# A change to a kernel

A Trainium2 kernel in raw Bass. Each change is traced through the code before it is run; then its result is given, and at the end why.

## The inputs

The reference program's inputs, by name, type and shape:

~~~text
x: float32 [3125, 256]
src: int32 [100000]
dst: int32 [100000]
edge_type_8: int32 [100000]
edge_weight: float32 [100000]
node_vec: float32 [3125]
L0_gnn_W1: float32 [256, 128]
L0_gnn_b1: float32 [128]
L0_gnn_W2: float32 [128, 64]
L0_gnn_b2: float32 [64]
L0_gnn_W3: float32 [64, 128]
L0_gnn_b3: float32 [128]
L0_gnn_W4: float32 [128, 256]
L0_gnn_b4: float32 [256]
L1_gnn_gat_w: float32 [256, 256]
L1_gnn_gat_a_src: float32 [4, 64]
L1_gnn_gat_a_tgt: float32 [4, 64]
L1_gnn_gat_b: float32 [256]
L1_gnn_ln_local_g: float32 [256]
L1_gnn_ln_local_b: float32 [256]
L1_gnn_ln_global_g: float32 [256]
L1_gnn_ln_global_b: float32 [256]
L1_gnn_ln2_g: float32 [256]
L1_gnn_ln2_b: float32 [256]
L1_gnn_in_proj_w: float32 [512, 256]
L1_gnn_conv_w: float32 [256, 4]
L1_gnn_conv_b: float32 [256]
L1_gnn_x_proj_w: float32 [48, 256]
L1_gnn_dt_proj_w: float32 [256, 16]
L1_gnn_dt_proj_b: float32 [256]
L1_gnn_A_log: float32 [256, 16]
L1_gnn_D_param: float32 [256]
L1_gnn_out_proj_w: float32 [256, 256]
L1_gnn_wl: float32 [256, 256]
L1_gnn_wg: float32 [256, 256]
L1_gnn_ff1_w: float32 [512, 256]
L1_gnn_ff1_b: float32 [512]
L1_gnn_ff2_w: float32 [256, 512]
L1_gnn_ff2_b: float32 [256]
L2_gnn_weights: float32 [3, 8, 256, 256]
L2_gnn_roots: float32 [3, 256, 256]
L2_gnn_biases: float32 [3, 256]
L3_gnn_W: float32 [256, 128]
L3_gnn_attn_l: float32 [2, 64]
L3_gnn_attn_r: float32 [2, 64]
L3_gnn_gat_bias: float32 [128]
L3_gnn_lin_W: float32 [128, 256]
L3_gnn_lin_b: float32 [256]
~~~

## The kernel

This version passes the check below. Parts that the changes do not touch are left out, as marked.

~~~python
from contextlib import ExitStack
import concourse.bass as bass
from concourse import mybir
F32, BF16, F16, I32 = mybir.dt.float32, mybir.dt.bfloat16, mybir.dt.float16, mybir.dt.int32
ALU, ACT, AX = mybir.AluOpType, mybir.ActivationFunctionType, mybir.AxisListType
P = 128
N = 3125
D = 256
T = -(-N // P)
NP = T * P
E = 100000
C = -(-E // P)
# ... lines 13 to 15 left out
HALF = NP // 2
REL = 8
BANK = 512
BANKS = [(b, min(b + BANK, NP)) for b in range(0, NP, BANK)]
NEG = -2.0 ** 100
EPS = 1e-5
J = 800
# ... lines 23 to 59 left out
    def sb(self, name, shape, dt=F32):
        return self.ctx.enter_context(self.nc.sbuf_tensor(f"{self.name}_{name}", shape, dt))
    def ps(self, name, shape, dt=F32):
        return self.ctx.enter_context(self.nc.psum_tensor(f"{self.name}_{name}", shape, dt))
    def sem(self, name):
        return self.ctx.enter_context(self.nc.semaphore(f"{self.name}_{name}"))
    def sems(self, *names):
        return [self.sem(n) for n in names]
# ... lines 68 to 102 left out
def edge_tables(nc, g, src, dst, kind):
    full = E // P
    tail = E - full * P
    R = CT - 1
    H = NG // 2
    W = CT * P
    with Phase(nc, "edge") as ph:
# ... lines 110 to 116 left out
        row = ph.sb("row", [H, 2, W])
# ... lines 118 to 279 left out
    first, count, shared, after = (eng.snap(r) for r in table)
# ... lines 281 to 285 left out
def adjacency(nc, g):
    with Phase(nc, "adj") as ph:
# ... lines 288 to 297 left out
        acc = [ph.ps(f"acc{k}", [P, BANK]) for k in range(4)]
# ... lines 299 to 479 left out
        self.s_st = ph.sem("st")
# ... lines 481 to 486 left out
def first_counts(nc, g, firsts):
    whole, below = firsts.whole, firsts.below
    with Phase(nc, "cnt") as ph:
# ... lines 490 to 495 left out
        acc = [ph.ps(f"acc{k}", [P, BANK]) for k in range(4)]
# ... lines 497 to 604 left out
class Weights:
    def __init__(self, nc, name, ph, g, loads, turns=()):
# ... lines 607 to 620 left out
        for to, a in self.loads:
# ... lines 622 to 632 left out
    def copy(self, act):
        for b, (n, o, no, k, ni) in enumerate(self.blocks):
            act.wait_ge(self.s_t, b + 1)
            self.nc.scalar.copy(self.turns[n][1][0:ni, k // P, o:o + no], self.tp[b % 2][0:ni, 0:no]).then_inc(self.s_c, 1)
def project(nc, name, g, x, weights, width, store, scale=None, extra=None, ones_at=None):
# ... lines 638 to 726 left out
def aggregate(nc, name, g, F, y, out, beside=None, y_dram=None):
    U = 5
    W = 3 * F
    with Phase(nc, name) as ph:
# ... lines 731 to 734 left out
        acc = [ph.ps(f"acc{u}", [P, BANK]) for u in range(U)]
        s_in = ph.sems(*(f"in{u}" for u in range(U)))
        s_free = ph.sems(*(f"free{u}" for u in range(U)))
        s_y, s_split, s_sum, s_out, s_v = ph.sems("y", "split", "sum", "out", "v")
        part = lambda k: split[:, :, k * F:(k + 1) * F]
# ... lines 740 to 796 left out
class Norm:
# ... lines 798 to 801 left out
        self.s_var, self.s_std, self.s_rec, self.s_out = ph.sems(*(f"{name}_{n}" for n in ("var", "std", "rec", "out")))
    def dve(self, nc, dve, v, x, gain=None, shift=None, before=None, done=None):
# ... lines 804 to 819 left out
        def finish(k):
            a, b = GROUPS[k]
            dve.wait_ge(self.s_out, b)
            if gain is not None:
                along = lambda r: r[:, :].unsqueeze(1).to_broadcast([P, b - a, D])
                v(nc.vector.tensor_tensor(x[:, a:b, :], x[:, a:b, :], along(gain), ALU.mult))
                v(nc.vector.tensor_tensor(x[:, a:b, :], x[:, a:b, :], along(shift), ALU.add))
            if done is not None:
                dve.sem_inc(done, 1)
# ... lines 829 to 836 left out
    def act(self, nc, act, x, before=None):
        for k in range(len(GROUPS) + 1):
# ... lines 839 to 844 left out
            if k:
                act.wait_ge(self.s_rec, k)
                for t in range(*GROUPS[k - 1]):
                    nc.scalar.activation(x[:, t, :], x[:, t, :], ACT.Identity, bias=self.less[:, t:t + 1],
                                         scale=self.std[:, t:t + 1]).then_inc(self.s_out, 1)
def nodes(a):
    return a.rearrange("(t p) f -> p t f", p=P)
def row(a):
    return a.partition_broadcast(P)
def load_x(nc, g, x, x_dram, firsts):
    with Phase(nc, "loadx") as ph:
# ... lines 856 to 862 left out
        s_ld, s_low, s_ind, s_sum, s_lst, s_h = ph.sems("ld", "low", "ind", "sum", "lst", "h")
# ... lines 864 to 914 left out
def gcn_tensors(top):
    F = 64
    return (top.sb("w12", [P, 2, F]), top.sb("w34", [F + 1, D]), top.sb("b1w2", [P, F]), top.sb("b2r", [P, F]),
            top.sb("b4r", [P, D]))
def gcn_weights(nc, g, ready, firsts, W1, b1, W2, b2, W3, b3, W4, b4):
    F = 64
    w12, w34, b1w2, b2r, b4r = ready
    with Phase(nc, "gcnw") as ph:
# ... lines 923 to 935 left out
        def _(sp):
            for to, a in ((w1[:, :, :], W1.rearrange("(k p) n -> p k n", p=P)), (w2[:, :], W2), (w3b[0:F, :], W3),
                          (w3b[F:F + 1, :], b3.rearrange("(o n) -> o n", o=1)), (w4[:, :], W4),
                          (b1c[:, :], b1.rearrange("(n o) -> n o", o=1)), (b2r[:, :], row(b2)), (b4r[:, :], row(b4))):
                sp.dma_start(to, a).then_inc(s_in, 16)
# ... lines 941 to 944 left out
        def _(pe):
# ... lines 946 to 948 left out
            nc.tensor.transpose(tp[:, D:D + F + 1], w3b[:, :], g.ident[0:F + 1, 0:F + 1]).then_inc(s_t, 1)
# ... lines 950 to 965 left out
def gcn_stack(nc, g, x_dram, ranking, early, top, w12, w34, b1w2, b2r, b4r, x_out):
    F = 64
    y_dram = nc.dram_tensor("gcn_y", (NP, F), F32).ap()
    project(nc, "gcnp", g, x_dram, w12, F, lambda t, out: [(y_dram[bass.ds(t * P, P), :], out[:, :])], scale=g.dinv)
    with Phase(nc, "gcns") as st:
# ... lines 971 to 1007 left out
        with Phase(nc, "gcno") as ph:
# ... lines 1009 to 1014 left out
            s_in, s_v, s_a, s_t, s_c, s_m, s_r, s_o, s_st = ph.sems("in", "v", "a", "t", "c", "m", "r", "o", "st")
# ... lines 1016 to 1045 left out
            def _(act):
                def before(group):
                    low = GROUPS[group + 1][0] if 0 < group < len(GROUPS) - 1 else 0 if group == 0 else T
                    high = GROUPS[min(group + 1, len(GROUPS) - 1)][1]
                    for k, pr in enumerate(pairs):
                        if low <= pr[0] < high:
                            act.wait_ge(s_t, k + 1)
                            nc.scalar.copy(turned[k % 2][:, 0:len(pr) * P], tp[k % 2][:, 0:len(pr) * P]).then_inc(s_c, 1)
# ... lines 1054 to 1072 left out
class Ranking:
# ... lines 1074 to 1078 left out
        self.before = ph.sb("before", [P, NP], BF16)
# ... lines 1080 to 1084 left out
    def keys(self):
        nc, g, key = self.nc, self.g, self.key
        whole = N // P
        with Phase(nc, "rankk") as ph:
# ... lines 1089 to 1093 left out
            s_in, s_k, s_st, s_kc, s_io, s_t, s_z = ph.sems("in", "k", "st", "kc", "io", "t", "z")
            block = ph.block()
            @block.gpsimd
            def _(pool):
                nc.gpsimd.iota(owni[:, :], [[P, T]], base=-HALF, channel_multiplier=1).then_inc(s_io, 1)
            @block.sync
            def _(sp):
# ... lines 1101 to 1107 left out
                sp.dma_start(key[:, :], row(key_dram.rearrange("o n -> (o n)"))).then_inc(s_kc, 16)
                sp.wait_ge(s_kc, 16)
            @block.tensor
            def _(pe):
                nc.tensor.transpose(tp[0:T, 0:P], g.outdeg[:, :], g.ident[:, :]).then_inc(s_t, 1)
                pe.wait_ge(s_k, 1)
                nc.tensor.transpose(tp[:, P:P + T], krow[:, :], g.ident[0:T, 0:T]).then_inc(s_t, 1)
# ... lines 1115 to 1124 left out
    def part(self, n):
        nc, key = self.nc, self.key
        start, end = n * T // 4, (n + 1) * T // 4
        def work(dve):
            v = Tick(self.s_v[n], dve)
            with dve.Fori(0, end - start, 1) as i:
                v.loop(i, 3)
                at = bass.ds(i + start, 1)
# ... lines 1133 to 1141 left out
def score_rows(nc, name, g, H, extra, row_dram, col0=0):
    W = extra.shape[2]
    half = [(0, 13), (13, T)]
    with Phase(nc, name) as ph:
        rows = [ph.sb(f"rows{k}", [13 * W, P]) for k in range(2)]
        tp = [ph.ps(f"tp{k}", [13 * W, P]) for k in range(2)]
        s_t, s_c, s_st = ph.sems("t", "c", "st")
        block = ph.block()
        @block.tensor
        def _(pe):
            for k, (a, b) in enumerate(half):
                nc.tensor.transpose(tp[k][0:(b - a) * W, :], extra[:, a:b, :].rearrange("p t c -> p (t c)"), g.ident[:, :]).then_inc(s_t, 1)
# ... lines 1154 to 1165 left out
def attention(nc, name, g, H, pr_dram, scores, agg_dram, by_target, floor=None, side=None):
    with Phase(nc, name) as top:
# ... lines 1168 to 1172 left out
        with Phase(nc, f"{name}m") as ph:
# ... lines 1174 to 1178 left out
            s_used, s_v, s_x = ph.sems("used", "v", "x")
            s_row = ph.sems(*(f"row{h}" for h in range(H)))
# ... lines 1181 to 1188 left out
            def _(sp):
                for h in range(H):
                    if h < 2:
                        sp.dma_start(gone[h][:, :], g.absent[h * P:(h + 1) * P, :]).then_inc(s_in[h], 16)
                    sp.dma_start(srow[:, h, :], row(rows_dram[h, :])).then_inc(s_row[h], 16)
# ... lines 1194 to 1204 left out
            def _(dve):
                dve.sem_inc(s_used, 2)
                def step(t, i, u):
# ... lines 1208 to 1215 left out
                    last.then_inc(s_x, 1)
                    dve.wait_ge(s_x, t + 1)
# ... lines 1218 to 1241 left out
        U = 5
        HP = H // 2
        NB = NJ * HP
        with Phase(nc, f"{name}x") as ph:
# ... lines 1246 to 1258 left out
            acc = [[ph.ps(f"acc{k}_{h}", [65, 2, BANK]) for h in range(2)] for k in range(2)]
            s_row, s_v, s_ready = ph.sems("row", "v", "ready")
            s_part = ph.sems(*(f"part{j}" for j in range(NJ if by_target else HP)))
            s_in = ph.sems(*(f"in{u}" for u in range(U)))
            s_z, s_bent, s_e, s_w, s_used, s_sum, s_out, s_st = ph.sems("z", "bent", "e", "w", "used", "sum", "out", "st")
            s_mp, s_low = ph.sems("mp", "low")
            R = T // U
# ... lines 1266 to 1281 left out
            def _(sp):
# ... lines 1283 to 1285 left out
                if by_target:
                    for j in range(NJ):
                        at = slice(j * J, (j + 1) * J)
                        for h in range(H):
                            sp.dma_start(t1[:, h, at], row(rows_dram[H + h, at])).then_inc(s_part[j], 16)
                            sp.dma_start(t2[:, h, at], row(m_dram[h, at])).then_inc(s_part[j], 16)
                else:
                    for h in range(2):
                        sp.dma_start(t1[:, h, :], row(rows_dram[H + h, :])).then_inc(s_part[0], 16)
                    sp.wait_ge(s_mp, 16)
                    for k in range(2):
                        sp.dma_start(allp[:, k, :], row(m_dram[k:k + 1, 0:P].rearrange("o p -> (o p)"))).then_inc(s_row, 16)
# ... lines 1298 to 1309 left out
            def _(dve):
                v = Tick(s_v, dve)
                if by_target:
                    for j in range(NJ):
                        at = slice(j * J, (j + 1) * J)
# ... lines 1315 to 1333 left out
                def scores_of(i, k, s, q, u):
                    dve.wait_ge(s_used, q + 1)
                    c, hp = columns(dve, i, k)
                    for h in range(1 if u in bend else 2):
                        to, row_h, s_h = w[u][:, h, :], t1[:, 2 * hp + h, bass.ds(c, J)], s08[:, bass.ds(s, 1), 2 * hp + h]
# ... lines 1339 to 1374 left out
            def _(act):
                if not by_target:
                    act.wait_ge(s_low, 1)
                    nc.scalar.activation(floor[:, :, :], floor[:, :, :], ACT.Exp).then_inc(s_low, 1)
                    act.wait_ge(s_low, 2)
                    nc.scalar.activation(floor[:, :, :], floor[:, :, :], ACT.Copy, scale=1e-16).then_inc(s_low, 1)
                act.wait_ge(s_ready, 1)
                if not by_target:
                    for h in range(2, H):
                        act.dma_start(t1[:, h, :], row(rows_dram[H + h, :])).then_inc(s_part[1], 16)
# ... lines 1385 to 1402 left out
                def end(i, k):
# ... lines 1404 to 1408 left out
                    last.then_inc(s_out, 1)
                    act.wait_ge(s_out, b + 3)
                    act.sem_inc(g.waited, 1)
                    at, hp = columns(act, i, k)
# ... lines 1413 to 1434 left out
            def _(pe):
                pe.sem_inc(s_used, U)
                pe.sem_inc(s_out, 2)
                halves = [(h, a) for h in range(2) for a in range(2)]
                def targets(i, k):
# ... lines 1440 to 1446 left out
                    pe.wait_ge(s_out, 2 * i + k + 1)
# ... lines 1448 to 1457 left out
def heads_to_nodes(nc, name, g, H, agg_dram, out, floor=None):
    with Phase(nc, name) as ph:
        part = [ph.sb(f"part{u}", [65, H, P]) for u in range(2)]
# ... lines 1461 to 1471 left out
        def _(sp):
            def step(t, i, u):
# ... lines 1474 to 1477 left out
                sp.dma_start(part[u][:, :, :], agg_dram[:, :, bass.ds(a, P)].rearrange("h c n -> c h n")).then_inc(s_in[u], 16)
            turns(sp, step)
        @block.tensor
        def _(pe):
            pe.sem_inc(s_t, 2)
            pe.sem_inc(s_o, 1)
            def step(t, i, u):
                pe.wait_ge(s_in[u], (i + 1) * 16)
                pe.wait_ge(s_o, t)
                for h in range(H):
                    last = nc.tensor.transpose(tp[u][:, h * 65:(h + 1) * 65], part[u][:, h, :], g.ident[0:65, 0:65])
# ... lines 1489 to 1508 left out
def score_weights(nc, name, g, W, turned, a_src, a_tgt, H, out):
    K = H * 64 // P
# ... lines 1511 to 1537 left out
class SortedInput:
# ... lines 1539 to 1541 left out
    def beside(self, ph, block):
        nc, g, inT = self.nc, self.g, self.inT
        buf = ph.sb("side_buf", [P, T * D])
        xsT = ph.sb("side_xsT", [P, 2, NP])
# ... lines 1546 to 1548 left out
        mm = [ph.ps(f"side_mm{u}", [P, BANK]) for u in range(4)]
# ... lines 1550 to 1569 left out
        def _(pe):
            pe.wait_ge(s_dma, SORTED)
            for t in range(T):
                if t > 1:
                    pe.wait_ge(s_c, t - 1)
                for k in range(2):
                    last = nc.tensor.transpose(tp[t % 2][:, k * P:(k + 1) * P], rows[:, t, k * P:(k + 1) * P], g.ident[:, :])
                last.then_inc(s_t, 1)
            pe.wait_ge(s_c, T)
            for q, (n, a, b) in enumerate(jobs):
                if q >= 4:
                    pe.wait_ge(s_ev, q - 3)
                for k in range(2):
                    last = nc.tensor.matmul(mm[q % 4][:, 0:b - a], inT[:, k, n * P:(n + 1) * P], xsT[:, k, a:b],
# ... lines 1584 to 1586 left out
        def _(act):
            for t in range(T):
                act.wait_ge(s_t, t + 1)
                nc.scalar.copy(xsT[:, :, t * P:(t + 1) * P], tp[t % 2][:, :].rearrange("p (k n) -> p k n", k=2)).then_inc(s_c, 1)
# ... lines 1591 to 1596 left out
def local_branch(nc, g, early, late, x_dram, gat_w, a_src, a_tgt, gat_b, gain, shift, hl_dram, raw_dram, z_dram):
# ... lines 1598 to 1602 left out
    with Phase(nc, "loc") as top:
# ... lines 1604 to 1611 left out
        with Phase(nc, "loco") as ph:
# ... lines 1613 to 1618 left out
            s_in, s_row, s_v, s_a, s_e, s_o, s_st = ph.sems("in", "row", "v", "a", "e", "o", "st")
# ... lines 1620 to 1625 left out
            def _(sp):
                for k, r in enumerate((gat_b, gain, shift)):
                    sp.dma_start(rows[:, k, :], row(r)).then_inc(s_row, 16)
# ... lines 1629 to 1639 left out
            def _(dve):
                v = Tick(s_v, dve)
                dve.wait_ge(s_row, 48)
                for k, (a, b) in enumerate(GROUPS):
                    dve.wait_ge(s_in, 16 * (k + 1))
                    part = h[:, a:b, :]
                    v(nc.vector.tensor_tensor(part, part, x[:, a:b, :], ALU.add))
                    v(nc.vector.tensor_tensor(part, part, rows[:, 0, :].unsqueeze(1).to_broadcast([P, b - a, D]), ALU.add))
                    nc.vector.tensor_scalar(w[:, a:b, :], part, 0.0, None, ALU.min).then_inc(s_a, 1)
# ... lines 1649 to 1654 left out
            def _(act):
                for k, (a, b) in enumerate(GROUPS):
                    act.wait_ge(s_a, k + 1)
                    nc.scalar.activation(w[:, a:b, :], w[:, a:b, :], ACT.Exp).then_inc(s_e, 1)
                norm.act(nc, act, h)
                late.copy(act)
def load_all(nc, name, jobs):
    with Phase(nc, name) as ph:
# ... lines 1663 to 1665 left out
        def _(sp):
            for to, a in jobs:
                with nc.allow_non_contiguous_dma(reason="small parameters"):
                    sp.dma_start(to, a).then_inc(s_in, 16)
            sp.wait_ge(s_in, 16 * len(jobs))
def moved_rows(nc, name, g, table, buf, scatter):
    with Phase(nc, name) as ph:
# ... lines 1673 to 1675 left out
        def _(pool):
            for t in range(T):
                at = bass.IndirectOffsetOnAxis(ap=g.rank[:, t:t + 1], axis=0)
                if scatter:
                    pool.indirect_dma_start(table, at, buf[:, t, :], None).then_inc(s_m, 16)
                else:
                    pool.indirect_dma_start(buf[:, t, :], None, table, at).then_inc(s_m, 16)
            pool.wait_ge(s_m, 16 * T)
def banked_products(nc, ph, name, block, jobs, evict):
    mm = [ph.ps(f"{name}_mm{k}", [P, BANK]) for k in range(4)]
    s_mm, s_ev = ph.sems(f"{name}_mm", f"{name}_ev")
    todo = [(n, a, b) for n in range(len(jobs)) for a, b in BANKS]
    @block.tensor
    def _(pe):
        for q, (n, a, b) in enumerate(todo):
# ... lines 1691 to 1697 left out
    def _(act):
        for q, (n, a, b) in enumerate(todo):
            act.wait_ge(s_mm, q + 1)
            evict(n, a, b, mm[q % 4][0:jobs[n][0], 0:b - a]).then_inc(s_ev, 1)
class MambaWeights:
    def __init__(self, nc, g, ph, conv_w, conv_b, x_w, dt_w, dt_b, A_log, D_par, out_w):
        S, R, K = 16, 16, 4
        self.xT = ph.sb("xT", [P, 2, R + 2 * S])
# ... lines 1706 to 1709 left out
        self.A = ph.sb("A", [P, 2, S])
        self.one = ph.sb("one", [P, 1])
        by_part = lambda a: a.rearrange("(k p) -> p k", p=P)
        self.early = Weights(nc, "mam", ph, g, [(self.cw[:, :, :], conv_w.rearrange("(k p) c -> p k c", p=P)),
                                                (self.cols[:, 0, :], by_part(conv_b)), (self.cols[:, 1, :], by_part(dt_b)),
                                                (self.cols[:, 2, :], by_part(D_par)),
                                                (self.A[:, :, :], A_log.rearrange("(k p) s -> p k s", p=P))],
                             [(x_w, self.xT), (dt_w, self.dtT), (out_w, self.outT)])
def mamba(nc, g, own, raw_dram, z_dram, ym_dram):
    S, R, K = 16, 16, 4
    dbc_dram = nc.dram_tensor("dbc", (R + 2 * S, NP), F32).ap()
    with Phase(nc, "mam") as top:
        xT, dtT, outT, cw, cols, A, one = own.xT, own.dtT, own.outT, own.cw, own.cols, own.A, own.one
        dt = top.sb("dt", [P, 2, NP])
        u = top.sb("u", [P, 2, NP])
        xsT = top.sb("xsT", [P, 2, NP])
        z = top.sb("z", [P, 2, NP])
        s_z = top.sem("z")
        with Phase(nc, "mama") as ph:
            raw = ph.sb("raw", [P, 2, K - 1 + NP])
            with Phase(nc, "mamac") as pp:
# ... lines 1731 to 1733 left out
                def _(dve):
                    v = Tick(s_v, dve)
                    v(nc.vector.memset(raw[:, :, 0:K - 1], 0.0))
                    for k in range(2):
                        dve.wait_ge(s_in, 16 * (k + 1))
                        v(nc.vector.tensor_scalar(xsT[:, k, :], raw[:, k, 0:NP], cw[:, k, 0:1], None, ALU.mult))
                        for c in range(1, K):
                            ins = nc.vector.scalar_tensor_tensor(xsT[:, k, :], raw[:, k, c:c + NP], cw[:, k, c:c + 1],
                                                                 xsT[:, k, :], ALU.mult, ALU.add)
# ... lines 1743 to 1745 left out
                def _(act):
                    for k in range(2):
                        act.wait_ge(s_c, k + 1)
                        nc.scalar.activation(xsT[:, k, :], xsT[:, k, :], ACT.Silu, bias=cols[:, 0, k:k + 1])
                @block.sync
                def _(sp):
                    for k in range(2):
                        if k:
                            sp.wait_ge(s_in, 16 * k)
                        sp.dma_start(raw[:, k, K - 1:], raw_dram[k]).then_inc(s_in, 16)
            with Phase(nc, "mamad") as pp:
                dbc = pp.sb("dbc", [R + 2 * S, NP])
                s_st = pp.sem("st")
                with Phase(nc, "mamae") as pq:
                    block = pq.block()
                    @block.sync
                    def _(sp):
                        sp.dma_start(z[:, :, :], z_dram.rearrange("k p n -> p k n")).then_inc(s_z, 16)
                    banked_products(nc, pq, "mamae", block,
                                    [(R + 2 * S, [(xT[:, k, :], xsT[:, k, :]) for k in range(2)])],
                                    lambda n, a, b, psum: nc.scalar.copy(dbc[:, a:b], psum))
                with Phase(nc, "mamag") as pq:
                    s_st = pq.sem("st")
                    block = pq.block()
                    banked_products(nc, pq, "mamag", block,
                                    [(P, [(dtT[0:R, 0, n * P:(n + 1) * P], dbc[0:R, :])]) for n in range(2)],
                                    lambda n, a, b, psum: nc.scalar.activation(dt[:, n, a:b], psum, ACT.Identity, bias=cols[:, 1, n:n + 1]))
                    @block.sync
                    def _(sp):
                        sp.dma_start(dbc_dram, dbc[:, :]).then_inc(s_st, 16)
                        sp.wait_ge(s_st, 16)
            with Phase(nc, "mamas") as pp:
                s_v, s_a, s_b = pp.sems("v", "a", "b")
                block = pp.block()
                @block.scalar
                def _(act):
                    a = Tick(s_a, act)
                    a(nc.scalar.activation(u[:, :, :], dt[:, :, :], ACT.Abs))
                    a(nc.scalar.activation(u[:, :, :], u[:, :, :], ACT.Exp, scale=-1.0))
                    act.wait_ge(s_v, 1)
                    a(nc.scalar.activation(u[:, :, :], u[:, :, :], ACT.Ln, bias=one[:, 0:1]))
                    nc.scalar.activation(A[:, :, :], A[:, :, :], ACT.Exp).then_inc(s_a, 1)
                @block.vector
                def _(dve):
                    v = Tick(s_v, dve)
                    v(nc.vector.memset(one[:, :], 1.0))
                    dve.wait_ge(s_a, 4)
                    v(nc.vector.scalar_tensor_tensor(dt[:, :, :], dt[:, :, :], 0.0, u[:, :, :], ALU.max, ALU.add))
                    v(nc.vector.tensor_tensor(u[:, :, :], dt[:, :, :], xsT[:, :, :], ALU.mult))
                    v(nc.vector.tensor_scalar(A[:, :, :], A[:, :, :], -1.0, None, ALU.mult))
# ... lines 1796 to 1880 stand in the diff
                outv = out[:, :, :].rearrange("p k n -> p (k n)").rearrange("p (t d) -> p t d", d=D)
                mm = [ph.ps(f"mm{k}", [P, BANK]) for k in range(4)]
                s_m, s_e, s_st = ph.sems("m", "e", "st")
                pairs = [range(a, min(a + 2, T)) for a in range(0, T, 2)]
                stores = [(0, 5), (5, 9), (9, len(pairs))]
                block = ph.block()
                @block.sync
                def _(sp):
                    for first, end in stores:
                        sp.wait_ge(s_e, end)
                        a, b = pairs[first][0], pairs[end - 1][-1] + 1
                        sp.dma_start(nodes(ym_dram)[:, a:b, :], outv[:, a:b, :]).then_inc(s_st, 16)
                    sp.wait_ge(s_st, 16 * len(stores))
                @block.tensor
                def _(pe):
                    for q, pr in enumerate(pairs):
                        if q > 3:
                            pe.wait_ge(s_e, q - 3)
                        for n, t in enumerate(pr):
                            for k in range(2):
                                last = nc.tensor.matmul(mm[q % 4][:, n * D:(n + 1) * D], yT[:, k, t * P:(t + 1) * P], outT[:, k, :],
                                                        start=k == 0, stop=k == 1)
                        last.then_inc(s_m, 1)
                @block.scalar
                def _(act):
                    for q, pr in enumerate(pairs):
                        act.wait_ge(s_m, q + 1)
                        nc.scalar.copy(outv[:, pr[0]:pr[-1] + 1, :].rearrange("p t d -> p (t d)"), mm[q % 4][:, 0:len(pr) * D]).then_inc(s_e, 1)
def mixed_branches(nc, g, x_dram, hl_dram, ym_dram, gg, gb, wl, wg, f1w, f1b, f2w, f2b, ng, nb, x_out, beside):
    with Phase(nc, "mixb") as top:
        lT = top.sb("lT", [P, 2, D])
        gT = top.sb("gT", [P, 2, D])
        f1T = top.sb("f1T", [P, 2, 2 * D])
        f2T = top.sb("f2T", [P, 4, D])
        f1c = top.sb("f1c", [P, 4])
        f2r = top.sb("f2r", [P, D])
        outer = top.sb("outer", [P, 2, D])
        x = top.sb("x", [P, T, D])
        y = top.sb("y", [P, T, D])
        hl = top.sb("hl", [P, T, D])
        early = Weights(nc, "mixb", top, g, [(f1c[:, :], f1b.rearrange("(c p) -> p c", p=P)), (f2r[:, :], row(f2b)), (outer[:, 0, :], row(ng)), (outer[:, 1, :], row(nb))],
                        [(wl, lT), (wg, gT), (f1w, f1T), (f2w, f2T)])
        with Phase(nc, "mixa") as ph:
# ... lines 1924 to 1926 left out
            s_in, s_row, s_v, s_o, s_st = ph.sems("in", "row", "v", "o", "st")
# ... lines 1928 to 1930 left out
            def _(sp):
                for k, r in enumerate((gg, gb)):
                    sp.dma_start(rows[:, k, :], row(r)).then_inc(s_row, 16)
# ... lines 1934 to 1942 left out
            def _(pool):
                for t in range(T):
                    at = bass.IndirectOffsetOnAxis(ap=g.rank[:, t:t + 1], axis=0)
                    pool.indirect_dma_start(y[:, t, :], None, ym_dram, at).then_inc(s_m, 16)
# ... lines 1947 to 1960 left out
            def _(act):
                early.copy(act)
                norm.act(nc, act, y)
        with Phase(nc, "mixc") as ph:
# ... lines 1965 to 1978 left out
            tp = ph.ps("tp", [P, BANK])
            ga = ph.ps("ga", [P, D])
            tq = ph.ps("tq", [P, D])
            mh = ph.ps("mh", [P, BANK])
            mo = ph.ps("mo", [P, D])
            (s_st,) = ph.pool_sems(g, 1)
            s_t, s_tc, s_g, s_gs, s_h, s_q, s_qc, s_m, s_mr, s_o, s_r, s_v = ph.sems(
                "t", "tc", "g", "gs", "h", "q", "qc", "m", "mr", "o", "r", "v")
            s_eps, s_shift, s_inner, s_std, s_fac, s_outer, s_out = ph.sems(
# ... lines 1988 to 1994 left out
            def _(pe):
                def turn(t):
                    if t:
                        pe.wait_ge(s_tc, t)
                    for c in range(4):
                        last = nc.tensor.transpose(tp[:, c * P:(c + 1) * P], (hl if c < 2 else y)[:, t, (c % 2) * P:(c % 2 + 1) * P], g.ident[:, :])
# ... lines 2001 to 2006 left out
                def mix_turned(t):
                    pe.wait_ge(s_h, t + 1)
                    for k in range(2):
                        last = nc.tensor.transpose(tq[:, k * P:(k + 1) * P], h[t % 2][:, k * P:(k + 1) * P], g.ident[:, :])
# ... lines 2011 to 2036 left out
            def _(act):
                def turned_in(t):
                    act.wait_ge(s_t, t + 1)
                    nc.scalar.copy(bothT[t % 2][:, :, :].rearrange("p c n -> p (c n)"), tp[:, :]).then_inc(s_tc, 1)
                def sigmoid(t):
                    act.wait_ge(s_g, t + 1)
                    if t:
                        act.wait_ge(s_h, t)
# ... lines 2045 to 2055 left out
                def normed(j):
                    act.wait_ge(s_fac, of[j] + 2)
                    nc.scalar.activation(x[:, j, :], x[:, j, :], ACT.Identity, bias=less[:, j:j + 1], scale=std[1][:, j:j + 1]).then_inc(s_out, 1)
# ... lines 2059 to 2063 left out
                for t in range(T):
                    act.wait_ge(s_q, t + 1)
                    nc.scalar.copy(hT[:, :, :].rearrange("p c n -> p (c n)"), tq[:, :]).then_inc(s_qc, 1)
# ... lines 2067 to 2091 left out
            def _(dve):
                v = Tick(s_v, dve)
                def mix(t):
                    if t:
                        dve.wait_ge(s_h, t)
# ... lines 2097 to 2099 left out
                    nc.vector.tensor_tensor(h[t % 2][:, :], dif[:, :], y[:, t, :], ALU.add).then_inc(s_h, 1)
                def finish(t):
                    dve.wait_ge(s_h, t + 1)
                    v(nc.vector.tensor_tensor(hl[:, t, :], h[t % 2][:, :], f2r[:, :], ALU.add))
                    dve.wait_ge(s_o, t + 1)
                    nc.vector.tensor_tensor(hl[:, t, :], hl[:, t, :], mo[:, :], ALU.add).then_inc(s_r, 1)
                    dve.wait_ge(s_r, t + 1)
                    v(nc.vector.bn_stats(stats[0][:, t, :], hl[:, t, :]))
                    nc.vector.bn_aggr(mv[0][:, t, :], stats[0][:, t, :]).then_inc(s_inner, 1)
# ... lines 2109 to 2128 left out
                for t in range(T):
                    if t + 1 < T:
                        mix(t + 1)
                    finish(t)
# ... lines 2133 to 2147 left out
            def _(pool):
                for j in range(T):
                    nc.gpsimd.tensor_tensor(x[:, j, :], x[:, j, :], outer[:, 1, :], ALU.add).then_inc(s_shift, 1)
                for a, b in BUNCH:
                    pool.wait_ge(s_out, b)
                    pool.dma_start(nodes(x_out)[:, a:b, :], x[:, a:b, :]).then_inc(s_st, 16)
                pool.wait_ge(s_st, 16 * len(BUNCH))
def relational_stack(nc, g, before, beside, x_dram, weights, roots, biases, x_out):
# ... lines 2156 to 2160 left out
    with Phase(nc, "rel") as top:
        own = top.sb("own", [P, T, D])
        bias = top.sb("bias", [P, L, D])
        with Phase(nc, "rel0w") as ph:
            w = ph.sb("w", [P, 2, (REL + 1) * D])
            before(Weights(nc, "rel0", ph, g, pieces(w, 0) + [(bias[:, n, :], row(biases[n])) for n in range(L)]))
# ... lines 2167 to 2174 left out
def gather_sum(nc, name, g, table, own, then=None, last=None):
    B, R = G_SUM, SLOTS
    WIDE = (REL + 1) * D
    NC = REL // 2
    with Phase(nc, name) as ph:
        rows = ph.sb("rows", [P, R, B, PIECES * D], BF16)
        at = ph.sb("at", [P, R * B], I32)
# ... lines 2182 to 2184 left out
        acc = [ph.ps(f"acc{u}", [P, BANK]) for u in range(2)]
        s_in = ph.pool_sems(g, R)
        s_landed, s_at, s_lane, s_hot, s_used, s_seen, s_sum, s_part, s_res = ph.sems(
            "landed", "at", "lane", "hot", "used", "seen", "sum", "part", "res")
        s_st = ph.sems("st0", "st1")
        if then:
# ... lines 2191 to 2195 left out
            both = ph.ps("both", [P, BANK])
# ... lines 2197 to 2204 left out
        else:
# ... lines 2206 to 2211 left out
            s_x, s_act, s_both, s_add, s_bn, s_var, s_std, s_rec, s_out, s_v = ph.sems(
# ... lines 2213 to 2220 left out
        def _(sp):
            if then:
                for to, a in load_weights(w):
                    sp.dma_start(to, a).then_inc(s_w, 16)
            else:
                sp.dma_start(x[:, :, :], nodes(x_dram)).then_inc(s_x, 16)
# ... lines 2227 to 2233 left out
            if not then:
                beside.loaded(sp)
                for k, (a, b) in enumerate(parts):
                    sp.wait_ge(s_out, b)
# ... lines 2238 to 2240 left out
        def _(pool):
            turns = turns_of(pool, g)
            with pool.Fori(0, turns, 1) as i:
                for u in range(R):
# ... lines 2245 to 2247 left out
                    for k in range(B):
                        n = u * B + k
                        pool.indirect_dma_start(rows[:, u, k, :], None, table,
                                                bass.IndirectOffsetOnAxis(ap=at[:, n:n + 1], axis=0)).then_inc(s_in[u], 16)
        @block.vector
        def _(dve):
# ... lines 2254 to 2259 left out
            def numbers(chunk):
# ... lines 2261 to 2263 left out
                nc.vector.tensor_copy(at[:, bass.ds(dve.snap(slot * B), B)], g.rows[:, bass.ds(chunk, B)]).then_inc(s_at, 1)
# ... lines 2265 to 2279 left out
            def evict(t, u, i):
# ... lines 2281 to 2289 left out
                nc.vector.tensor_tensor(res[u][:, :], acc[u][:, 0:D], own_of(t), ALU.add).then_inc(s_part, 1)
                dve.wait_ge(s_part, t + 1)
                nc.vector.tensor_tensor(res[u][:, :], res[u][:, :], acc[u][:, D:2 * D], ALU.add).then_inc(s_res, 1)
            def keep(t):
                dve.wait_ge(s_root, t + 1)
                dve.wait_ge(s_res, t + 2)
                nc.vector.tensor_tensor(own_of(t), mo[:, :], next_bias, ALU.add).then_inc(s_own, 1)
# ... lines 2297 to 2325 left out
            if not then:
                nc.vector.memset(eps[:, :], EPS).then_inc(s_v, 1)
                dve.sem_inc(s_add, 2)
                dve.wait_ge(s_x, 16)
# ... lines 2330 to 2378 left out
        def _(pe):
# ... lines 2380 to 2396 left out
            def visit(a, hot_slot, row_slot, fresh, ends, after=None):
                for k in range(B):
                    to = hot[:, bass.ds(hot_slot, 1), :, k].rearrange("p a n -> p (a n)")
                    row = rows[:, bass.ds(row_slot, 1), k, :].rearrange("p a d -> p (a d)")
# ... lines 2401 to 2425 left out
            def end(a):
                nc.tensor.matmul(acc[a][:, 0:1], g.zeros[:, 0:P], g.zeros[:, 0:1], start=False, stop=True).then_inc(s_sum, 1)
# ... lines 2428 to 2440 left out
            def half(t, n, k):
# ... lines 2442 to 2494 left out
        def _(act):
# ... lines 2496 to 2501 left out
            def top(t, u, i):
# ... lines 2503 to 2506 left out
                for n in range(NC):
                    act.wait_ge(s_mm, t * NC + (n + 1))
                    nc.scalar.copy(prod[u][:, pair(n), 0, :], product(n)).then_inc(s_hi, 1)
            def middle(t, u):
                for n in range(NC):
                    act.wait_ge(s_rest, t * NC + (n + 1 + NC))
                    nc.scalar.copy(prod[u][:, pair(n), 1, :], rest[n][:, :, :]).then_inc(s_mid, 1)
# ... lines 2514 to 2523 left out
            def scaled(k):
# ... lines 2525 to 2528 left out
                for t in range(a, b):
                    nc.scalar.activation(x[:, t, :], x[:, t, :], ACT.Identity, bias=less[:, t:t + 1], scale=std[:, t:t + 1]).then_inc(s_out, 1)
# ... lines 2531 to 2557 left out
def last_attention(nc, g, weights, WT, x_dram, a_l, a_r, bias, lin_w, lin_b, out):
    H = 2
    F = H * 64
    pr_dram = nc.dram_tensor("last_rows", (NP, H * 65 + 2 * H), F32).ap()
    agg_dram = nc.dram_tensor("last_agg", (H, 65, NP), F32).ap()
    with Phase(nc, "las") as top:
# ... lines 2564 to 2569 left out
        with Phase(nc, "laso") as ph:
# ... lines 2571 to 2582 left out
            s_in, s_x, s_v, s_a, s_t, s_c, s_m, s_r, s_o, s_st = ph.sems("in", "x", "v", "a", "t", "c", "m", "r", "o", "st")
# ... lines 2584 to 2586 left out
            def _(sp):
                for to, a in ((lw[:, :], lin_w), (br[:, :], row(bias)), (lr[:, :], row(lin_b))):
                    sp.dma_start(to, a).then_inc(s_in, 16)
                sp.dma_start(x[:, :, :], nodes(x_dram)).then_inc(s_x, 16)
# ... lines 2591 to 2613 left out
            def _(act):
                def before(group):
                    low = GROUPS[group + 1][0] if 0 < group < len(GROUPS) - 1 else 0 if group == 0 else T
                    high = GROUPS[min(group + 1, len(GROUPS) - 1)][1]
                    for k, pr in enumerate(pairs):
                        if low <= pr[0] < high:
                            act.wait_ge(s_t, k + 1)
                            nc.scalar.copy(turned[k % 2][:, 0:len(pr) * P], tp[k % 2][:, 0:len(pr) * P]).then_inc(s_c, 1)
                norm.act(nc, act, x, before)
            @block.vector
            def _(dve):
# ... lines 2625 to 2628 left out
                dve.wait_ge(s_x, 16)
# ... lines 2630 to 2651 left out
def first_table(nc, name, g, x_dram, w, bias, own, table):
    NC = REL // 2
    with Phase(nc, name) as ph:
# ... lines 2655 to 2731 left out
        def _(act):
            def turned_in(t, u):
                act.wait_ge(s_tp, t + 3)
                nc.scalar.copy(turned[u][:, :, :].rearrange("p k n -> p (k n)"), tp[u][:, :]).then_inc(s_turn, 1)
            def step(t, i, u):
# ... lines 2737 to 2740 left out
                for n in range(NC):
                    act.wait_ge(s_mm, t * NC + (n + 1))
                    nc.scalar.copy(prod[u][:, pair(n), 0, :], product(n)).then_inc(s_hi, 1)
                for n in range(NC):
                    act.wait_ge(s_rest, t * NC + (n + 1 + NC))
                    nc.scalar.copy(prod[u][:, pair(n), 1, :], rest[n][:, :, :]).then_inc(s_mid, 1)
# ... lines 2747 to 2775 left out
def counts_in(act, g, t, to, s_cnt, s_dense):
    act.wait_ge(s_dense, t + 1)
    act.sem_inc(g.waited, 1)
    at = t if isinstance(t, int) else act.snap(t)
    act.dma_start(to[:, :, :], g.firsts[bass.ds(at, 1), :, :, :].rearrange("t p k x -> p (t k) x")).then_inc(s_cnt, 16)
def dense_sum(nc, pe, g, t, u, passes, prod, cnt, dense, s_low, s_cnt, s_dense):
    half = t // 2 if isinstance(t, int) else pe.snap((t - u) // 2)
    pe.wait_ge(s_low, t * (REL // 2) + REL // 2)
    pe.wait_ge(s_cnt[u], half * 16 + 16)
    pe.sem_inc(g.waited, 1)
    with pe.Fori(0, passes, 1) as k:
        for r in range(REL):
            to = cnt[u][:, bass.ds(k, 1), r * P:(r + 1) * P].rearrange("p k d -> p (k d)")
# ... lines 2789 to 2799 left out
def program(nc, x, src, dst, kind, noise, gcn, local, ssm, mix, rel, last, out):
    ctx = ExitStack()
    with ctx:
        g = Shared()
        def sb(name, shape, dt=F32):
            return ctx.enter_context(nc.sbuf_tensor(f"g_{name}", shape, dt))
        def dram(name, shape, dt=F32):
            return nc.dram_tensor(name, shape, dt).ap()
        g.ident = sb("ident", [P, P])
# ... lines 2809 to 2816 left out
        g.groups = sb("groups", [1, T, 2, PER], I32)
# ... lines 2818 to 2826 left out
        g.spans = sb("spans", [1, T, 4], I32)
# ... lines 2828 to 2874 left out
        with Phase(nc, "last") as ph:
            W = last[0]
# ... lines 2877 to 2907 left out
~~~

## The check

Each version is built for the chip and then run in the instruction-level simulator with its race detector on. The run must end, and the outputs must be finite and agree with the reference within bounds. A version can fail by a data race, a semaphore race, a deadlock, NaN or inf, wrong values, a read of memory that it has not written, or a refusal by the build. The simulator fills memory that was never written with NaN and refuses most reads of bytes that still belong to an earlier tile. The race detector takes semaphore waits and drains, with what follows from them, as order. Queue order serves between TensorE's matmuls and transposes, except in the row-tile case below; on another engine it does not order a compute instruction's write after an earlier compute instruction's read, whatever the distance. It also counts as data races, when nothing orders them, two engines on one PSUM bank and 32-partition quadrant, reads included; two matmuls from different row tiles of one tiling mode into one bank and quadrant; and two Pool instructions in which different Q7 cores both read or both write the same 16 partitions, the cores being counted from each operand's start partition. A wait on an engine's compute instruction covers its earlier compute instructions. Most reads of SBUF or PSUM bytes last written under another tensor's name are refused, padding included.

## Change 1, to the kernel above

~~~diff
--- before.py
+++ after.py
@@ -1796,85 +1796,88 @@
         with Phase(nc, "mamb") as mid:
             yT = mid.sb("yT", [P, 2, NP])
             with Phase(nc, "mambs") as ph:
-                RB, RS = 4, 3
+                RB, RS, PARTS = 3, 3, 4
+                LONG = NP // PARTS
                 through = ph.sb("through", [P, 2, P])
-                bc = [ph.sb(f"bc{n}", [P, HALF]) for n in range(RB)]
-                st = [ph.sb(f"st{k}", [P, HALF]) for k in range(RS)]
-                carry = ph.sb("carry", [P, S])
-                acc = ph.ps("acc", [P, 4 * BANK])
-                dA = ph.ps("dA", [P, 4 * BANK])
-                s_thr, s_dA, s_x, s_h, s_kept, s_hc, s_y, s_out = ph.sems(
-                    "thr", "dA", "x", "h", "kept", "hc", "y", "out")
-                s_bc = ph.sems(*(f"bc{n}" for n in range(RB)))
-                spans = [(a, min(a + BANK, HALF)) for a in range(0, HALF, BANK)]
-                groups = [(ct, half) for ct in range(2) for half in range(2)]
-                todo = [(ct, half, n) for ct, half in groups for n in range(S)]
-                when = lambda half: slice(half * HALF, (half + 1) * HALF)
+                bB, bC = ([ph.sb(f"b{m}{k}", [P, LONG]) for k in range(RB)] for m in "BC")
+                xt, yt = ([ph.sb(f"{m}t{k}", [P, LONG]) for k in range(RS)] for m in "xy")
+                carry = ph.sb("carry", [P, 2, S])
+                acc = [ph.ps(f"acc{ct}", [P, 2 * BANK]) for ct in range(2)]
+                dA = [ph.ps(f"dA{k}", [P, 2 * BANK]) for k in range(2)]
+                s_thr, s_dA, s_x, s_h, s_kept, s_hc, s_y, s_out = ph.sems("thr", "dA", "x", "h", "kept", "hc", "y", "out")
+                s_B, s_C = (ph.sems(*(f"{m}{k}" for k in range(RB))) for m in "BC")
+                spans = [(a, min(a + BANK, LONG)) for a in range(0, LONG, BANK)]
+                todo = [(part, n, ct) for part in range(PARTS) for n in range(S) for ct in range(2)]
+                when = lambda part: slice(part * LONG, (part + 1) * LONG)
                 block = ph.block()
                 @block.sync
                 def _(sp):
-                    for q, (ct, half, n) in enumerate(todo):
-                        for m in range(2):
-                            r = 2 * q + m
-                            if r >= RB:
-                                sp.wait_ge(s_hc if m else s_x, (r - RB) // 2 + 1)
+                    for w in range(PARTS * S):
+                        part, n = divmod(w, S)
+                        for m, (to, landed, used) in enumerate(((bB, s_B, s_x), (bC, s_C, s_hc))):
+                            if w >= RB:
+                                sp.wait_ge(used, 2 * (w - RB + 1))
                             at = R + m * S + n
-                            sp.dma_start(bc[r % RB][:, :],
-                                         row(dbc_dram[at:at + 1, when(half)].rearrange("o n -> (o n)"))).then_inc(s_bc[r % RB], 16)
+                            sp.dma_start(to[w % RB][:, :],
+                                         row(dbc_dram[at:at + 1, when(part)].rearrange("o n -> (o n)"))).then_inc(landed[w % RB], 16)
                 @block.gpsimd
                 def _(pool):
-                    for q, (ct, half, n) in enumerate(todo):
-                        r = 2 * q
-                        pool.wait_ge(s_bc[r % RB], 16 * (r // RB + 1))
+                    for q, (part, n, ct) in enumerate(todo):
+                        w = q // 2
+                        pool.wait_ge(s_B[w % RB], 16 * (w // RB + 1))
                         if q >= RS:
-                            pool.wait_ge(s_y, q - RS + 1)
-                        if q >= 2:
-                            pool.wait_ge(s_hc, q - 1)
-                        nc.gpsimd.tensor_tensor(st[q % RS][:, :], u[:, ct, when(half)], bc[r % RB][:, :], ALU.mult).then_inc(s_x, 1)
+                            pool.wait_ge(s_h, q - RS + 1)
+                        nc.gpsimd.tensor_tensor(xt[q % RS][:, :], u[:, ct, when(part)], bB[w % RB][:, :], ALU.mult).then_inc(s_x, 1)
                 @block.scalar
                 def _(act):
-                    for q, (ct, half, n) in enumerate(todo):
-                        if q:
-                            act.wait_ge(s_h, q)
-                        nc.scalar.activation(dA[:, 0:HALF], dt[:, ct, when(half)], ACT.Exp, scale=A[:, ct, n:n + 1]).then_inc(s_dA, 1)
+                    def keep(q):
+                        part, n, ct = todo[q]
+                        if part < PARTS - 1:
+                            act.wait_ge(s_h, q + 1)
+                            nc.scalar.copy(carry[:, ct, n:n + 1], dA[q % 2][:, LONG - 1:LONG]).then_inc(s_kept, 1)
+                    for q, (part, n, ct) in enumerate(todo):
+                        if q >= 2:
+                            keep(q - 2)
+                            act.wait_ge(s_kept, min(q - 1, 2 * S * (PARTS - 1)))
+                            act.wait_ge(s_hc, q - 1)
+                        nc.scalar.activation(dA[q % 2][:, 0:LONG], dt[:, ct, when(part)], ACT.Exp, scale=A[:, ct, n:n + 1]).then_inc(s_dA, 1)
                 @block.vector
                 def _(dve):
                     for ct in range(2):
                         nc.vector.tensor_scalar(through[:, ct, :], g.ident[:, :], cols[:, 2, ct:ct + 1], None, ALU.mult).then_inc(s_thr, 1)
-                    def finish(k):
-                        ct, half = groups[k]
+                    def finish(part, ct):
                         dve.wait_ge(s_z, 16)
-                        dve.wait_ge(s_y, S * (k + 1))
-                        nc.vector.tensor_tensor(yT[:, ct, when(half)], acc[:, 0:HALF], z[:, ct, when(half)], ALU.mult).then_inc(s_out, 1)
-                    for q, (ct, half, n) in enumerate(todo):
-                        r, tile = 2 * q + 1, st[q % RS]
+                        dve.wait_ge(s_y, 2 * S * part + 2 * (S - 1) + ct + 1)
+                        nc.vector.tensor_tensor(yT[:, ct, when(part)], acc[ct][:, 0:LONG], z[:, ct, when(part)], ALU.mult).then_inc(s_out, 1)
+                    for q, (part, n, ct) in enumerate(todo):
+                        w, h = q // 2, dA[q % 2][:, 0:LONG]
                         dve.wait_ge(s_x, q + 1)
                         dve.wait_ge(s_dA, q + 1)
-                        if half:
-                            dve.wait_ge(s_kept, ct * S + n + 1)
-                        nc.vector.tensor_tensor_scan(tile[:, :], dA[:, 0:HALF], tile[:, :], carry[:, n:n + 1] if half else 0.0,
+                        if part:
+                            dve.wait_ge(s_kept, q - 2 * S + 1)
+                        nc.vector.tensor_tensor_scan(h, h, xt[q % RS][:, :], carry[:, ct, n:n + 1] if part else 0.0,
                                                      ALU.mult, ALU.add).then_inc(s_h, 1)
-                        if q and n == 0:
-                            finish(q // S - 1)
+                        if part and n == 0:
+                            finish(part - 1, ct)
                         dve.wait_ge(s_h, q + 1)
-                        if not half:
-                            nc.vector.tensor_copy(carry[:, n:n + 1], tile[:, HALF - 1:HALF]).then_inc(s_kept, 1)
-                            dve.wait_ge(s_kept, ct * S + n + 1)
-                        dve.wait_ge(s_bc[r % RB], 16 * (r // RB + 1))
-                        nc.vector.tensor_tensor(tile[:, :], tile[:, :], bc[r % RB][:, :], ALU.mult).then_inc(s_hc, 1)
-                    finish(len(groups) - 1)
+                        dve.wait_ge(s_C[w % RB], 16 * (w // RB + 1))
+                        if q >= RS:
+                            dve.wait_ge(s_y, q - RS + 1)
+                        nc.vector.tensor_tensor(yt[q % RS][:, :], h, bC[w % RB][:, :], ALU.mult).then_inc(s_hc, 1)
+                    for ct in range(2):
+                        finish(PARTS - 1, ct)
                 @block.tensor
                 def _(pe):
                     pe.wait_ge(s_thr, 2)
-                    for q, (ct, half, n) in enumerate(todo):
+                    for q, (part, n, ct) in enumerate(todo):
                         if n == 0:
-                            if q:
-                                pe.wait_ge(s_out, q // S)
+                            if part:
+                                pe.wait_ge(s_out, 2 * (part - 1) + ct + 1)
                             for a, b in spans:
-                                nc.tensor.matmul(acc[:, a:b], through[:, ct, :], xsT[:, ct, half * HALF + a:half * HALF + b], start=True, stop=False)
+                                nc.tensor.matmul(acc[ct][:, a:b], through[:, ct, :], xsT[:, ct, part * LONG + a:part * LONG + b], start=True, stop=False)
                         pe.wait_ge(s_hc, q + 1)
                         for a, b in spans:
-                            last = nc.tensor.matmul(acc[:, a:b], g.ident[:, :], st[q % RS][:, a:b], start=False, stop=n == S - 1)
+                            last = nc.tensor.matmul(acc[ct][:, a:b], g.ident[:, :], yt[q % RS][:, a:b], start=False, stop=n == S - 1)
                         last.then_inc(s_y, 1)
             with Phase(nc, "mamo") as ph:
                 out = dt
~~~

### Trace

1. The hunk, in order.
   - Constants: RB 4 to 3, new PARTS = 4, LONG = 3200 // 4 = 800.
   - SBUF: `bc` and `st` become `bB`, `bC` (3 each) and `xt`, `yt` (3 each), all [128, 800]; `carry` becomes [P, 2, S].
   - PSUM: `acc` becomes two tensors of 2 banks, `dA` two tensors of 2 banks.
   - Semaphores: `s_bc` becomes `s_B` and `s_C`, three each.
   - `todo` runs part, n, ct: 4 × 16 × 2 = 128 entries.
   - sync: two DMAs per w, 64 trips.
   - gpsimd: product into `xt`.
   - scalar: new `keep`, which copies the carry from `dA`; the exponent goes into `dA[q % 2]`.
   - vector: scan in place in `dA`, multiply into `yt`, `finish(part, ct)`.
   - tensor: accumulates `yt` into `acc[ct]`.

2. Space. The old SBUF total was 4 × 6400 + 3 × 6400 = 44800 bytes per partition. The new one is 12 × 3200 = 38400, plus 64 more for `carry`, so it shrinks. PSUM was 4 + 4 banks and is now 2 × 2 + 2 × 2 = 8 banks, the same. 800 fp32 is 3200 bytes, inside 4096. `spans` is (0, 512), (512, 800), so each matmul stays in one bank. The space question closes.

3. Operand legality. The scan reads `h` (PSUM) and `xt` (SBUF) with a pointer scalar from `carry` (SBUF), and writes fp32 to PSUM. The multiply takes `h` and `bC`. The Trainium skill's PSUM page allows VectorE at most one tensor input from PSUM, and each instruction has one. The Pool product touches only SBUF. ScalarE writes and reads fp32 in PSUM. All legal.

4. DMA buffers. Is `bB[w % 3]` refilled too early? At w = 3 sync waits `s_x` >= 2, which is products q = 0 and 1, the two users of w = 0. At w = 63 it waits for 122, so q = 120 and 121, the users of w = 60. `bC` does the same through `s_hc`. Each slot has its own semaphore, at most one DMA in flight per slot, and consumers wait 16 × (w // 3 + 1). Closed.

5. `xt` slots. At q = 3 Pool waits `s_h` >= 1, so scan 0, the only reader of `xt[0]`, is done. At q = 127 it waits for 125, which is scan 124. The multiply no longer writes this tile. Closed.

6. `yt` slots. Multiply 3 waits `s_y` >= 1, that is, PE's read of `yt[0]`. Multiply 127 waits for 125. PE at q waits `s_hc` >= q + 1. Closed.

7. `acc`. PE at q = 32 (part 1, n 0, ct 0) waits `s_out` >= 1; DVE at q = 32 scans, then `finish(0, 0)` waits `s_y` >= 0 + 30 + 0 + 1 = 31, given after PE's q = 30. At q = 33 `finish(0, 1)` waits for 32, and PE's q = 31 needs only `s_hc` 32, already given. PE then needs `s_out` >= 2. No cycle. DVE reads of `acc[0]` meet PE writes to `acc[1]` only, in other banks; PE does not return to `acc[0]` until `s_out` 1. At the end `finish(3, 0)` waits 127 and `finish(3, 1)` waits 128. Both closed. The start flag clears a bank that only one group uses. Closed.

8. Overwriting `dA`. The exponent for q = 2 overwrites `dA[0]`. Before it come `keep(0)`, a wait on `s_kept` >= min(1, 96) = 1 and a wait on `s_hc` >= 1, so both the carry copy and multiply 0 are done. At q = 98, `keep(96)` is idle because part 3 is last, and the wait is min(97, 96) = 96, reachable since keep increments for q 0 to 95. `s_hc` >= 97 covers the readers. No hang, and no early overwrite.

9. `carry`. Scan 32 waits `s_kept` >= 1, which `keep(0)` gives. `keep(32)` rewrites the same column after `s_h` >= 33, so after scan 32 has read it. The index ct, n matches q − 32 because 32 entries make up a part. Column 799 is the last of the part, so the value is right.

10. Concurrent use of a `dA` bank. `keep(q)` runs on ScalarE: `act.wait_ge(s_h, q + 1)` and then `nc.scalar.copy(carry[:, ct, n:n + 1], dA[q % 2][:, LONG - 1:LONG])`. On VectorE, after the scan: `dve.wait_ge(s_h, q + 1)`, a wait on `s_C`, perhaps one on `s_y`, then the multiply reading `h`, which is `dA[q % 2][:, 0:LONG]`. Element 799 lies in the second bank of that tensor (512 to 1023), and the multiply's columns 512 to 799 lie in the same bank, on all four quadrants. Does anything order these two reads?
    - q = 0: the copy needs `s_h` >= 1; the multiply needs `s_h` >= 1 and `s_C[0]` >= 16. The multiply waits on no `s_kept` in part 0. The copy waits on no `s_hc`: in the loop `act.wait_ge(s_hc, q - 1)` stands after `keep(q - 2)`, so for index 0 it comes after the copy has been issued. Before it only the exponents 0 and 1 are on the queue.
    - q = 40 (part 1): the DVE wait is `s_kept` >= 9, covering keep 8, not keep 40. `keep(40)` waits `s_h` >= 41; the previous loop trip has waited `s_hc` >= 40, which is multiply 39. Neither covers multiply 40.
    - q = 95: same shape; from q = 96 on there is no copy.
    The removed code had the copy on VectorE itself, followed by a wait on `s_kept` before the multiply, with both reading an SBUF tile. Moving the copy to ScalarE and the tile into PSUM leaves two engines reading one bank with no order between them.

11. Are reads against reads harmless? The PSUM page of the Trainium skill says that two engines on one bank and quadrant collide, ScalarE-read with VectorE-read included, and the check counts exactly that as a data race. Both instructions are released by the same increment of `s_h`, so the overlap does not rest on an unlikely schedule. This suspicion stays open and is a fault, repeated for 96 values of q.

12. Other pairs on `dA`: exponent q + 1 writes `dA[(q + 1) % 2]` while DVE works on `dA[q % 2]`, in different banks. No further fault.

13. Weighing. Space, legality, buffer reuse, semaphore values, the carry and the accumulation all hold, and no wait is unreachable. The values read would be right in program terms. The remaining fault is the unordered ScalarE copy and VectorE multiply on the second bank of `dA[q % 2]`, met already at q = 0. The forecast is a data race of the PSUM bank kind.

Verdict before the run: it fails with a data race (chance of passing: 4 in 100).

### Result

The version failed with a data race.

~~~text
PsumBankConflict: PSUM bank conflict (core 0): DVE READ(mambs_dA0) and the earlier Activation READ(mambs_dA0) both use PSUM bank 5, partitions 0-31, and nothing orders them: the earlier instruction is Activation instruction #1360 and engine DVE is only synchronized with Activation instructions through #1358.
Prior Instruction I-12543 : ACT TensorCopy wait:S[mambs_h]>=1 out=[dt.float32@mambs_carry_set:[[32, 128], [1, 1]]] in=[dt.float32@mambs_dA0_set+799:[[1024, 128], [1, 1]]]  update:S[mambs_kept]++1
Current Instruction I-13121 : DVE TensorTensor wait:S[mambs_C0]>=16 out=[dt.float32@mambs_yt0_set:[[800, 128], [1, 800]]] in=[dt.float32@mambs_dA0_set:[[1024, 128], [1, 800]], dt.float32@mambs_bC0_set:[[800, 128], [1, 800]]] op=AluOpType.mult  update:S[mambs_hc]++1
~~~

## Trying a fix

Step 10 found it: `keep(0)`, waiting `mambs_h` >= 1, reads element 799 of `mambs_dA0`, while multiply 0, with its own wait on `mambs_C0` >= 16, reads the same tile. VectorE must wait for `s_kept` >= q + 1 before each multiply in parts 0 to 2.

~~~diff
--- before.py
+++ after.py
@@ -1861,4 +1861,6 @@
                             finish(part - 1, ct)
                         dve.wait_ge(s_h, q + 1)
+                        if part < PARTS - 1:
+                            dve.wait_ge(s_kept, q + 1)
                         dve.wait_ge(s_C[w % RB], 16 * (w // RB + 1))
                         if q >= RS:
~~~

Each copy now lies between scan q and multiply q, so the two reads of the bank cannot overlap. The new risk is a cycle: ScalarE reaches `keep(q)` after exponent q + 1, which needs `s_hc` >= q, that is, multiply q - 1, never multiply q. The count q + 1 ends at 96, which `keep(95)` gives in trip 97; part 3 does not wait. No memory is added. What remains is a second fault that the first one hid. Chance of passing: 90 in 100.

The patched version passed the check.

The run confirms in the simulator, not on a chip, that ordering each copy before its multiply closes the race without a deadlock. It cures the fault and keeps the change. It gives up an overlap: `keep(q)` stands behind exponent q + 1, so multiply q now waits for that exponent too. The cause's "must wait" is too strong: the copy could instead wait on `s_hc` >= q + 1.

## Why change 1 failed

The rule is in the Trainium skill's PSUM page: a ScalarE read together with a VectorE read in one bank and quadrant raised the hardware error on every execute measured. Before the change, VectorE did both, waited on `s_kept` in between, and read an SBUF tile. A chip would be harmed, where the reads overlap in time.

The trace in hindsight. The forecast was right, and by the reported cause. Step 10 decided it, by setting the two instructions' waits side by side, and step 11 applied the read-against-read rule. The message confirms the pair at q = 0; that the same gap recurs for the other 95 copies follows from the code but was not shown by a run. The patched version leaves the slot counts of steps 4 to 7 unchanged, and its pass agrees with them in the simulator.

To carry over. When two engines access one PSUM bank in the same 32-partition quadrant, as after a copy is moved to another engine or its source into PSUM, check that waits or drains order the two accesses in one direction or the other, reads against reads included; a shared wait on the producer does not order the readers against each other.
